# A change to a kernel

A Trainium2 kernel in raw Bass. Each change is traced through the code before it is run; then its result is given, and at the end why.

## The inputs

The reference program's inputs, by name, type and shape:

~~~text
x: float32 [4, 256, 256]
fside_BxSxS_0: float32 [4, 256, 256]
cond_512: float32 [4, 64]
L0_cond_w: float32 [256]
L0_cond_u: float32 [256]
L0_ffn_w_router: float32 [256]
L0_ffn_wq: float32 [256, 2048]
L0_ffn_bq: float32 [2048]
L0_ffn_wk: float32 [256, 1024]
L0_ffn_bk: float32 [1024]
L0_ffn_wv: float32 [256, 1024]
L0_ffn_bv: float32 [1024]
L0_ffn_wo: float32 [2048, 256]
L0_ffn_w_gate: float32 [256, 1024]
L0_ffn_w_up: float32 [256, 1024]
L0_ffn_w_down: float32 [1024, 256]
L0_ffn_ln1_w: float32 [256]
L0_ffn_ln2_w: float32 [256]
L1_cond_w: float32 [256]
L1_cond_u: float32 [256]
L1_ffn_gate_w: float32 [256, 64]
L1_ffn_bias: float32 [64]
L1_ffn_w_gate: float32 [64, 256, 96]
L1_ffn_w_up: float32 [64, 256, 96]
L1_ffn_w_down: float32 [64, 96, 256]
L1_ffn_ws_gate: float32 [256, 96]
L1_ffn_ws_up: float32 [256, 96]
L1_ffn_ws_down: float32 [96, 256]
L2_cond_w: float32 [256]
L2_cond_u: float32 [256]
L2_ffn_gate_w: float32 [8, 256]
L2_ffn_w_up: float32 [704, 256]
L2_ffn_w_gate: float32 [704, 256]
L2_ffn_w_down: float32 [256, 704]
L2_ffn_up_A: float32 [8, 16, 256]
L2_ffn_up_B: float32 [8, 704, 16]
L2_ffn_gate_A: float32 [8, 16, 256]
L2_ffn_gate_B: float32 [8, 704, 16]
L2_ffn_down_A: float32 [8, 16, 704]
L2_ffn_down_B: float32 [8, 256, 16]
L3_cond_w: float32 [256]
L3_cond_u: float32 [256]
L3_ffn_w_gating: float32 [2, 256, 1024]
L3_ffn_w_linear: float32 [1024, 256]
~~~

## The kernel

This version passes the check below. Parts that the changes do not touch are left out, as marked.

~~~python
from contextlib import ExitStack
import numpy as np
import concourse.bass as bass
import concourse.mybir as mybir
F32, BF16, U32, I32, I16 = (mybir.dt.float32, mybir.dt.bfloat16, mybir.dt.uint32, mybir.dt.int32, mybir.dt.int16)
F32R = mybir.dt.float32r
ALU = mybir.AluOpType
ACT = mybir.ActivationFunctionType
AX = mybir.AxisListType
P = 128
B, T, C = 4, 256, 256
N = B * T
CT = C // P
NT = N // P
TD = 64
LAYERS = 4
CHUNK = 512
NCH = N // CHUNK
# ... lines 19 to 25 left out
E1, K1, F1, G1, KG1 = 64, 6, 96, 8, 4
CAP = 2 * (2 * 128 * K1 // E1)
SLOTS = E1 * CAP
ST = SLOTS // P
GE = 8
NG = E1 // GE
GS = GE * CAP
GT = GS // P
ROW = C + E1
HALF = P // 2
RUN4 = 7 * CAP
RUN_PIECE = ((0, 0), (1, CAP)), ((1, 2 * CAP + 16), (2, 3 * CAP + 16)), ((2, 4 * CAP + 32), (3, 5 * CAP + 32))
# ... lines 38 to 43 stand in the diff
F3 = 1024
F3T = F3 // P
E4_MIN = 2.0 ** -6
E4_NAN = 2.0 ** 119.15
E4_TOP = 2.0 ** 128 / 465.0
K_ID, K_IOTA, K_DESC = 0, P, P + N
K_CAUS = K_DESC + N
# ... lines 51 to 53 left out
K_EM = K_JM + 1 + B
K_PL = K_EM + ST * E1
K_W = K_PL + 2 * GE
# ... lines 57 to 59 left out
EUK_MAX = float(np.exp(np.float32(30.0)))
DEN_MIN = 1e-8
GAIN_MIN = 2.0 ** -40
def build(nc, I, out):
    ctx = ExitStack()
    with ctx:
# ... lines 66 to 68 left out
        def S(name):
            if name not in sems:
                sems[name] = ctx.enter_context(nc.semaphore(name))
            return sems[name]
        xT, kT, ekT, ekvT, cT = (sb(n, [P, CT, N]) for n in ("xT", "kT", "ekT", "ekvT", "cT"))
# ... lines 74 to 91 left out
        bank = [ctx.enter_context(nc.psum_tensor(f"bank{i}", [P, CHUNK], F32)) for i in range(8)]
        scratch = nc.dram_tensor("token_rows", [N + 1, ROW], F32, kind="Internal").ap()
        pair_weights = nc.dram_tensor("pair_weights", [2, N], F32, kind="Internal").ap()
        ident = const[:, K_ID:K_ID + P]
        iota = const[:, K_IOTA:K_IOTA + N]
        desc = const[:, K_DESC:K_DESC + N]
# ... lines 98 to 103 left out
        def at(off, *dims, rows=P, buf=None):
            buf = arena if buf is None else buf
            n = int(np.prod(dims))
            assert off + n <= (AC if buf is arena else A2), (off, dims)
            v = buf[0:rows, off:off + n]
            if len(dims) == 2:
                v = v.rearrange("p (a b) -> p a b", b=dims[1])
            if len(dims) == 3:
                v = v.rearrange("p (a b c) -> p a b c", b=dims[1], c=dims[2])
            return v
# ... lines 114 to 130 left out
        wbat = at(o, CT, B * B); o += CT * B * B
        scr = at(o, T, rows=B); m8a = at(o + 256, 8, rows=B); o += 264
# ... lines 133 to 135 left out
        GW = GE * (2 * CT * F1 + C)
        ring = [dict(gu=at(i * GW, GE, CT, 2 * F1), d=at(i * GW + 2 * GE * CT * F1, GE, C, rows=F1)) for i in range(2)]
        o = 2 * GW
        xg = at(o, XRING, ROW)
        sc1, sb1, tm1, mk1, w1 = (at(o + i * 512, NT, E1) for i in range(5))
        hi4, lo4 = at(o + 2560, 64, 4), at(o + 2816, 64, 4)
        hi2, mi2, lo2 = (at(o + 3072 + 128 * i, 64, 2) for i in range(3)); zrow = at(o + 3456, ROW, rows=1); o += XRING * ROW
        XW = GS + HALF - CAP
# ... lines 144 to 150 stand in the diff
        gw1 = at(4096, CT, E1, buf=arena2)
        wsg, wsu = at(4224, CT, F1, buf=arena2), at(4416, CT, F1, buf=arena2)
        wsd = at(4608, C, rows=F1, buf=arena2)
        bias1 = at(4864, E1, buf=arena2)
        gs1, m8b = at(o, NT, G1), at(o + 64, NT, 8); o += 256
        gmk = at(o + 256, 64); o += 384
        m8c = at(o, NT, 8); o += 192
        ws1, wr1 = at(o, NT), at(o + 8, NT); o += 16
        vhalf = at(o, CAP); v48 = at(o + CAP, CAP, rows=E1); o += 2 * CAP
        tokf, toki, wslot = at(o, ST), at(o + ST, ST), at(o + 2 * ST, ST); o += 3 * ST
        m8d = at(o, 8, rows=E1); o += 8
# ... lines 162 to 168 left out
        zu, zg = at(o, N), at(o + N, N); o += 2 * N
        lbuf = [at(512 * i, 512, buf=arena2) for i in range(8)]
        mtb = at(9728, N // 2, rows=2 * E2).bitcast(BF16)
        gw2 = wrb[:, 0:CT * E2].rearrange("p (a b) -> p a b", b=E2)
        spread2 = wrb[0:2 * E2, CT * E2:CT * E2 + 3 * P // 2].bitcast(BF16).rearrange("p (i c) -> p i c", i=3)
        cw8 = at(3072, T, rows=2 * B, buf=arena2)
# ... lines 175 to 180 stand in the diff
        assert o <= AC, o
        c8 = wA[:, 0, :].bitcast(BF16).rearrange("p (a b) -> p a b", a=CT)
        mg3, tmp3 = wB, wD
# ... lines 184 to 207 left out
        def _(sp):
            sp.dma_start(kT[:, 0, :], I["kT"][:, 0, :]).then_inc(S("k0_in"), 16)
            sp.dma_start(condb[:], I["cond"].rearrange("(o b) t -> o b t", o=1).to_broadcast([P, B, TD])).then_inc(S("vec_cond_in"), 16)
# ... lines 211 to 214 left out
            sp.dma_start(wrb[:], I["w_router"].rearrange("(o c) -> o c", o=1).to_broadcast([P, C])).then_inc(S("const_in"), 16)
# ... lines 216 to 225 left out
            for dst, name in ((gw1, "gate_w1"), (wsg, "ws_gate"), (wsu, "ws_up"), (wsd, "ws_down")):
                sp.dma_start(dst, I[name]).then_inc(S("small1_in"), 16)
            sp.dma_start(bias1, I["bias1"].rearrange("(o c) -> o c", o=1).to_broadcast([P, E1])).then_inc(S("small1_in"), 16)
            sp.wait_ge(S("scatter0_done"), 4)
            sp.wait_ge(S("x1_ready"), 4)
            def experts(g):
# ... lines 232 to 234 left out
                e = slice(g * GE, (g + 1) * GE)
                for h in range(2):
                    half = slice(h * GE // 2, (h + 1) * GE // 2)
                    sp.dma_start(r["gu"][:, half], I["w_gateup1"][:, e][:, half]).then_inc(S(f"ring{g % 2}_in"), 16)
# ... lines 239 to 245 stand in the diff
            sp.wait_ge(S("w1_ready"), 1)
            sp.dma_start(scratch[0:N, C:ROW].rearrange("(t p) c -> p t c", p=P), w1).then_inc(S("rows_out"), 16)
            for g in range(2, NG):
                experts(g)
            sp.wait_ge(S("ffn1_done"), NG - 1)
            for dst, name in ((gw2, "gate_w2"), (wug2, "w_upgate2"), (aup, "up_A"), (aga, "gate_A"), (bup, "up_B"), (bga, "gate_B")):
                sp.dma_start(dst, I[name]).then_inc(S("w2a_in"), 16)
# ... lines 253 to 261 left out
            sp.dma_start(pair_weights.rearrange("k (b t) -> (k b) t", b=B), cw8).then_inc(S("cw_out"), 16)
            sp.wait_ge(S("cw_out"), 16)
            for k in range(2):
                sp.dma_start((c1b, c2b)[k], pair_weights[k:k + 1, :].to_broadcast([P, N])).then_inc(S("cw_in"), 16)
            sp.wait_ge(S("ratio_ready"), LAYERS - 1)
# ... lines 267 to 276 left out
        def _(pool):
            steps = [0]
            def step(ins):
                steps[0] += 1
                ins.then_inc(S("pool_step"), 1)
                pool.wait_ge(S("pool_step"), steps[0])
# ... lines 283 to 289 stand in the diff
                last = g.memset(xgT[i][:, :, GS:XW], 0.0)
            last.then_inc(S("pads_ready"), 1)
            pool.wait_ge(S("toki_ready"), 1)
# ... lines 293 to 301 left out
            for it in range(NCH * H2T):
                ch, f = divmod(it, H2T)
                su, t1, c1, t2, c2, mix = l2bufs(it)
                cc = slice(ch * CHUNK, (ch + 1) * CHUNK)
                r1, r2 = rows2(it, 0), rows2(it, 1)
                pool.wait_ge(S("h2_ready"), 2 * it + 1)
                g.tensor_tensor(c1[r1], t1[r1], c1b[r1, cc], ALU.mult).then_inc(S("ch_ready"), 1)
# ... lines 309 to 317 left out
                g.tensor_tensor(mix[r1], c1[r1], c2[r1], ALU.add).then_inc(S("ch_ready"), 1)
        @block.scalar
        def _(act):
            steps = [0]
            def step(ins):
                steps[0] += 1
                ins.then_inc(S("act_step"), 1)
                act.wait_ge(S("act_step"), steps[0])
            s = nc.scalar
            def euk(l):
                for ct in range(CT):
# ... lines 329 to 331 left out
                    else:
                        if l == 1:
                            act.wait_ge(S("num0_done"), 2 * ct + 2)
                        else:
                            act.wait_ge(S("quot_terms"), 2 * CT * (l - 2) + ct + 1)
                        s.activation(wD[:, ct, :], kT[:, ct, :], ACT.Exp, bias=u).then_inc(S("euk_ready"), 1)
            def scaled(l, kind):
                for ct in range(CT):
# ... lines 340 to 342 left out
                    elif (l, kind) == (2, 0):
                        act.wait_ge(S("c0_ready"), B)
                    else:
                        act.wait_ge(S("ratio_ready"), l - 2 + kind if l == 3 else 1)
# ... lines 347 to 362 left out
            def gate(l):
                for ct in range(CT):
# ... lines 365 to 368 left out
                    s.activation(cT[:, ct, :], xT[:, ct, :], ACT.Sigmoid).then_inc(S("sig_ready"), 1)
            def gate2():
                for i in range(4):
# ... lines 372 to 374 left out
                    s.activation(cT[:, ct, cc], xT[:, ct, cc], ACT.Sigmoid).then_inc(S("sig_ready"), 1)
            def gate3(ch):
                cc = slice(ch * CHUNK, (ch + 1) * CHUNK)
                act.wait_ge(S("x3_ready"), 2 * ch + 2)
                s.activation(cT[:, :, cc], xT[:, :, cc], ACT.Sigmoid).then_inc(S("sig3_ready"), 1)
            def gate_up3(it):
# ... lines 381 to 384 left out
                s.copy(g3[h], bank[2 * h][:]).then_inc(S("g3_ready"), 1)
                if pair >= 2:
                    act.wait_ge(S("prod3"), pair - 1)
                s.copy(u3[pair % 2][:, h, :], bank[2 * h + 1][:]).then_inc(S("u3_ready"), 1)
# ... lines 389 to 408 left out
            for j in range(4):
                act.wait_ge(S("ctr0_done"), j + 1)
                s.copy(ctok0[:, 2 * j:2 * j + 2, :], bank[1 + j][:].rearrange("p (a c) -> p a c", a=2)).then_inc(S("ctok0_ready"), 1)
            euk(1)
            scaled(2, 0)
            for j in range(2):
                act.wait_ge(S("ohT_done"), j + 1)
                s.copy(onehotT[:, 4 * j:4 * j + 4, :], bank[6 + j][:].rearrange("p (a c) -> p a c", a=4)).then_inc(S("ohT_ready"), 1)
# ... lines 417 to 424 left out
            for j in range(2):
                act.wait_ge(S("qkv_done"), 7 + j)
                s.copy(vtok[:, 4 * j:4 * j + 4, :], bank[6 + j][:].rearrange("p (a c) -> p a c", a=4)).then_inc(S("v_ready"), 1)
            for j in range(6):
                act.wait_ge(S("qkT_done"), j + 1)
                s.copy(qkT[:, 4 * j:4 * j + 4, :], bank[j][:].rearrange("p (a c) -> p a c", a=4)).then_inc(S("qkT_ready"), 1)
# ... lines 431 to 437 left out
            for j in range(4):
                act.wait_ge(S("probT_done"), j + 1)
                s.copy(probT[:, 4 * j:4 * j + 4, :], bank[4 + j][:].rearrange("p (a c) -> p a c", a=4)).then_inc(S("probT_ready"), 1)
            for j in range(4):
                act.wait_ge(S("pv_done"), j + 1)
                s.copy(oT0[:, 4 * j:4 * j + 4, :], bank[j][:].rearrange("p (a c) -> p a c", a=4)).then_inc(S("oT0_ready"), 1)
# ... lines 444 to 450 left out
            s.activation(sc1, bank[4][:].rearrange("p (a c) -> p a c", a=NT), ACT.Sigmoid).then_inc(S("score1"), 1)
            scaled(2, 1)
            for j in range(4):
                act.wait_ge(S("ctr1_done"), j + 1)
                s.copy(ctok1[:, 2 * j:2 * j + 2, :], bank[j][:].rearrange("p (a c) -> p a c", a=2)).then_inc(S("ctok1_ready"), 1)
            act.wait_ge(S("picked1"), 1)
            for t in range(NT):
                last = s.activation(tm1[:, t, :], w1[:, t, :], ACT.Copy, scale=1 / 2.5, accum_out=ws1[:, t:t + 1])
            last.then_inc(S("ws1_ready"), 1)
            act.wait_ge(S("wr1_ready"), 1)
# ... lines 461 to 463 left out
            for j in range(2):
                act.wait_ge(S("shg_done"), j + 1)
                s.activation(shg[:, j * CHUNK:(j + 1) * CHUNK], bank[5 + 2 * j][0:F1, :], ACT.Silu).then_inc(S("shg_ready"), 1)
            def rows_in(g):
                for ct in range(CT):
# ... lines 469 to 471 left out
                    s.copy(xgT[g % 2][:, ct, 0:GS], bank[6 + ct][:, 0:GS]).then_inc(S("xgT_ready"), 1)
# ... lines 473 to 478 left out
            def hidden_copy(g, j):
# ... lines 480 to 482 left out
                s.copy(h1[:, RUN4 * j:RUN4 * j + 8 * CAP].rearrange("f (e c) -> f e c", c=2 * CAP)[:, :, 0:CAP],
                       bank[4 + j][0:F1, 0:4 * HALF].rearrange("f (e c) -> f e c", c=HALF)[:, :, 0:CAP]).then_inc(S("h1_ready"), 1)
# ... lines 485 to 519 left out
            def z2_copy(i):
                j, z = divmod(i, 2)
                act.wait_ge(S("z2_done"), i + 1)
                s.copy((zu, zg)[z][:, j * CHUNK:(j + 1) * CHUNK], bank[Z2_BANK[i]][:]).then_inc(S("z2_read"), 1)
            def mask_copy(n, dst):
                act.wait_ge(S("mb2_done"), n + 1)
# ... lines 526 to 534 stand in the diff
            mask_copy(0, m1b[:, halves[0]])
            for it in range(NCH * H2T):
                su, t1, c1, t2, c2, mix = l2bufs(it)
                bu = bank[2 * (it % 2)]
                for k in range(2):
                    if it == NCH * H2T - 1 and k:
# ... lines 541 to 545 left out
                    if it == 0 and k == 0:
                        mask_copy(2, m2b[:, halves[0]])
                        mask_copy(3, m1b[:, halves[1]])
# ... lines 549 to 555 left out
            for it in range(NCH * F3T):
# ... lines 557 to 563 left out
                if it == F3T + 3:
                    for ct in range(CT):
                        act.wait_ge(S("down3_done"), F3T // 2)
                        s.copy(y3[ct], bank[6 + ct][:]).then_inc(S("y3_ready"), 1)
            for ct in range(CT):
                act.wait_ge(S("down3_done"), F3T)
                act.wait_ge(S("out_ready"), ct + 1)
                s.copy(y3[ct], bank[4 + ct][:]).then_inc(S("y3_ready"), 1)
        @block.vector
        def _(dve):
            steps = [0]
            def step(ins):
                steps[0] += 1
                ins.then_inc(S("dve_step"), 1)
                dve.wait_ge(S("dve_step"), steps[0])
# ... lines 579 to 599 left out
            def back_again(l, kind, ct):
                buf = (den_buf, num_buf)[kind][l]
                for b in range(B):
                    x = back(buf, ct, b, 0, T)
                    v.tensor_tensor_scan(x, dec[:, 2 * l + ct, b:b + 1].to_broadcast([P, T]), x, ends[:, kind, ct, b:b + 1],
                                         ALU.mult, ALU.add).then_inc(S(("den_scans", "num_scans")[kind]), 1)
            def den(l, ct):
                dve.wait_ge(S("euk_ready"), CT * l + ct + 1)
                dve.wait_ge(S("den_scans"), 8 * l + 4 * ct + 4)
                last = v.scalar_tensor_tensor(den_buf[l][:, ct, :], wD[:, ct, :], EUK_MAX, den_buf[l][:, ct, :], ALU.min, ALU.add)
                if ct == CT - 1:
                    last.then_inc(S("den_ready"), 1)
            def num_own(l, ct):
                v.scalar_tensor_tensor(wD[:, ct, :], wD[:, ct, :], EUK_MAX, kT[:, ct, :], ALU.min, ALU.mult).then_inc(S("num_own"), 1)
            def num(l, ct):
# ... lines 615 to 631 stand in the diff
                    dve.wait_ge(S("sig_ready"), 2 * l + ct + 1)
                    v.tensor_tensor(cT[:, ct, :], cT[:, ct, :], ratio[l % 2][:, ct, :], ALU.mult).then_inc(S("c_ready"), 1)
            for ct in range(CT):
# ... lines 635 to 643 left out
            step(v.tensor_scalar(tf[:], tf[:], 1.0, None, ALU.add))
            step(v.reciprocal(tf[:], tf[:]))
            step(v.tensor_scalar(dsc[:], tf[:], 0.5, 0.5, ALU.mult, ALU.add))
            step(v.tensor_scalar(nosc[:], tf[:], -0.2, -0.8, ALU.mult, ALU.add))
# ... lines 648 to 652 left out
            for ct in range(CT):
# ... lines 654 to 656 left out
                if ct == 0:
# ... lines 658 to 661 left out
                    v.engine_nop().then_inc(S("gain_ready"), 1)
# ... lines 663 to 699 left out
            for b in range(B):
                v.tensor_scalar(onehot[:, b * T:(b + 1) * T], bank[5][:, 0:T], jrank, ofbatch[:, b:b + 1],
                                ALU.is_equal, ALU.mult).then_inc(S("onehot_ready"), 1)
# ... lines 703 to 709 left out
            def sumsq(x, c):
                step(v.tensor_tensor(sq, x, x, ALU.mult))
                step(v.reduce_sum(col0[:, c:c + 1], sq, AX.X))
                v.tensor_scalar(col0[:, c:c + 1], col0[:, c:c + 1], 1.0 / C, 1e-6, ALU.mult, ALU.add).then_inc(S("ssq0"), 1)
# ... lines 714 to 727 left out
            for j in range(6):
# ... lines 729 to 736 left out
                v.tensor_tensor(qk[:, 4 * j:4 * j + 4, :], rot_a.rearrange("p (h c) -> p h c", h=4),
                                rot_b.rearrange("p (h c) -> p h c", h=4), ALU.add).then_inc(S("qk_ready"), 1)
# ... lines 739 to 741 left out
            def att_peak(j):
# ... lines 743 to 745 left out
                v.tensor_scalar(m, m, -float(1 / np.sqrt(HD)), None, ALU.mult).then_inc(S("att_max"), 1)
            def att_share(j):
# ... lines 748 to 751 left out
                v.tensor_tensor(a, a, m.unsqueeze(2).to_broadcast([P, 4, P]), ALU.mult).then_inc(S("att_ready"), 1)
# ... lines 753 to 789 left out
            for i in range(4):
# ... lines 791 to 793 left out
                v.tensor_tensor(xx, xx, bank[i][:], ALU.add).then_inc(S("x1_ready"), 1)
# ... lines 795 to 817 left out
            for t in range(NT):
                last = v.match_replace(gs1[:, t, :], m8b[:, t, :], gs1[:, t, :], PICKED)
            step(last)
            step(v.tensor_scalar(gmk, gs1.rearrange("p t g -> p (t g)"), PICKED, None, ALU.not_equal))
            step(v.scalar_tensor_tensor(tm1.rearrange("p t (g e) -> p (t g) e", g=G1), gmk.unsqueeze(2).to_broadcast([P, 64, 8]), LOW, s8,
                                        ALU.mult, ALU.add))
            for t in range(NT):
# ... lines 825 to 827 left out
            for t in range(NT):
                last = v.match_replace(tm1[:, t, :], m8c[:, t, :], tm1[:, t, :], PICKED)
            step(last)
            early_late = "p (i h) e -> p h i e"
            v.tensor_scalar(mk1.rearrange(early_late, h=2), tm1.rearrange("p (h i) e -> p h i e", h=2), PICKED, None,
                            ALU.is_equal).then_inc(S("mk1_ready"), 1)
# ... lines 834 to 853 stand in the diff
            step(v.tensor_scalar(tokf.rearrange("p (g t) -> p t g", t=GT), bank[4][:, 0:ST].rearrange("p (t g) -> p t g", t=GT),
                                 -1.0, float(N), ALU.mult, ALU.add))
            v.tensor_copy(toki.bitcast(U32), tokf).then_inc(S("toki_ready"), 1)
            def shared_product(j):
                dve.wait_ge(S("shg_ready"), j + 1)
                dve.wait_ge(S("shu_done"), j + 1)
                cc = slice(j * CHUNK, (j + 1) * CHUNK)
                v.tensor_tensor(shg[:, cc], shg[:, cc], bank[j][0:F1, :], ALU.mult).then_inc(S("shh_ready"), 1)
            back_again(2, 0, 0)
# ... lines 863 to 865 left out
            back_again(2, 0, 1)
# ... lines 867 to 872 left out
            def slot_onehot(g, t):
# ... lines 874 to 876 left out
                v.tensor_scalar(onehot1[:, t, :], iota, tokf[:, i:i + 1], None, ALU.is_equal).then_inc(S("onehot1_ready"), 1)
            def slot_rest(g, t):
                i = g * GT + t
                dve.wait_ge(S("outw_ready"), i + 1)
                v.tensor_tensor(rows1[:, i % RRING, 1, :], outw[:, t, :], rows1[:, i % RRING, 0, :].bitcast(F32),
                                ALU.subtract).then_inc(S("rows1_ready"), 1)
            def mask_spreads():
# ... lines 884 to 888 left out
                v.tensor_tensor(spread2[:, 1, :], spread2[:, 2, :], spread2[:, 0, :], ALU.subtract).then_inc(S("spread2_ready"), 1)
            for g in range(NG):
# ... lines 891 to 909 left out
                if g == 3:
                    forth(3, 0, 1)
                    back_again(3, 0, 1)
                if g == 4:
                    newton(2, 1)
                    quotient(2)
# ... lines 916 to 919 left out
                if g == 6:
                    back_again(3, 1, 0)
                    forth(3, 1, 1)
                if g == 7:
                    num_own(3, 0)
# ... lines 925 to 934 stand in the diff
                if g == 2:
                    back_again(3, 0, 0)
                if g == 3:
                    newton(2, 0)
                if g == 5:
                    forth(3, 1, 0)
                if g == 6:
                    back_again(3, 1, 1)
# ... lines 943 to 945 left out
            dve.wait_ge(S("ratio_ready"), 2)
            for ct in range(CT):
                for ch in range(NCH):
                    cc = slice(ch * CHUNK, (ch + 1) * CHUNK)
                    dve.wait_ge(S("scat1_done"), ST - 1 + ct)
                    v.tensor_tensor(xT[:, ct, cc], xT[:, ct, cc], bank[2 * ct + ch][:], ALU.add).then_inc(S("x2_ready"), 1)
                for ch in range(NCH):
                    cc = slice(ch * CHUNK, (ch + 1) * CHUNK)
# ... lines 954 to 962 stand in the diff
            v.tensor_copy(v16.rearrange("p h (k b) -> p b h k", b=B), v82.rearrange("p (b h) k -> p b h k", h=2)[:, :, :, 0:2])
            for t in range(NT):
                last = v.max_index(i82[:, t, :].bitcast(U32), v82[:, t, :], lg2[:, t, :])
            step(last)
            step(v.tensor_copy(i82f, i82.bitcast(U32)))
            for k in range(2):
# ... lines 969 to 980 stand in the diff
            v.tensor_tensor(zu1[:, c0], zu[:, c0], bank[6][:], ALU.mult).then_inc(S("zm_ready"), 1)
            v.tensor_tensor(zg1[:, c0], zg[:, c0], bank[6][:], ALU.mult).then_inc(S("zm_ready"), 1)
            dve.wait_ge(S("exp2"), 1)
            step(v.reciprocal(soft8[:, 2:3], soft8[:, 1:2]))
            v.tensor_scalar(cw8, cw8, soft8[:, 2:3], None, ALU.mult).then_inc(S("cw2_ready"), 1)
# ... lines 986 to 991 stand in the diff
                dve.wait_ge(S("mb2_ready"), 4)
                if k == 0:
                    v.tensor_tensor(zu1[:, c1], zu[:, c1], m1b[:, c1], ALU.mult).then_inc(S("zm_ready"), 1)
# ... lines 995 to 998 left out
            def cond3(ch, part):
                cc = slice(ch * CHUNK, (ch + 1) * CHUNK)
                c, m, t = cT[:, :, cc], mg3[:, :, cc], tmp3[:, :, cc]
# ... lines 1002 to 1008 left out
                if part == 2:
                    step(v.tensor_tensor(low3[:, :, cc], t, m, ALU.subtract))
                    step(v.tensor_scalar(nan3, low3[:, :, cc], E4_NAN, 0.0, ALU.mult, ALU.mult))
                    v.tensor_tensor(c8[:, :, cc], low3[:, :, cc], nan3, ALU.add).then_inc(S("c8_ready"), 1)
            def round_weights(i, part):
                raw, dst = ((wA, wg3[:, 0, :]), (wB, wg3[:, 1, :]), (wC, wl3))[i]
# ... lines 1015 to 1023 left out
                if part == 3:
                    step(v.tensor_scalar(grid, raw, E4_NAN, 0.0, ALU.mult, ALU.mult))
                    if len(dst.shape) == 3:
                        dst = dst.rearrange("p a b -> p (a b)")
# ... lines 1028 to 1036 left out
            def masked_down(ch):
# ... lines 1038 to 1043 left out
                v.tensor_tensor(d1, d1, d2, ALU.add).then_inc(S("dm2_ready"), 1)
            def add2(ch):
                for ct in range(CT):
                    dve.wait_ge(S("y2_done"), ch + 1)
                    xx = xT[:, ct, ch * CHUNK:(ch + 1) * CHUNK]
                    v.tensor_tensor(xx, xx, bank[4 + ct][:], ALU.add).then_inc(S("x3_ready"), 1)
            for it in range(NCH * H2T):
# ... lines 1051 to 1075 left out
                if it == H2T + 1:
                    v.engine_nop().then_inc(S("w3_ready"), 1)
# ... lines 1078 to 1082 left out
            def out3(ch):
                for ct in range(CT):
# ... lines 1085 to 1087 left out
                    v.tensor_tensor(r3[ct], xT[:, ct, ch * CHUNK:(ch + 1) * CHUNK], y3[ct], ALU.add).then_inc(S("out_ready"), 1)
            LAST = NCH * F3T // 2 - 1
            def hidden3(pair, h):
# ... lines 1091 to 1094 left out
                first = v.tensor_tensor(a, gg3[pair % 2][:, one, :], u3[pair % 2][:, one, :], ALU.mult)
                if h:
                    first.then_inc(S("prod3"), 1)
# ... lines 1098 to 1130 left out
        def _(pe):
            mm, tr = nc.tensor.matmul, nc.tensor.transpose
# ... lines 1133 to 1144 left out
            for j in range(4):
# ... lines 1146 to 1151 left out
                mm(bank[j][:], ident, ratio[1][:, ct, cc], start=False, stop=True).then_inc(S("den0_done"), 1)
            for j in range(4):
# ... lines 1154 to 1159 left out
                mm(bank[4 + j][:], ident, wD[:, ct, cc], start=False, stop=True).then_inc(S("num0_done"), 1)
# ... lines 1161 to 1200 left out
            for j in range(8):
# ... lines 1202 to 1204 left out
                for ct in range(CT):
                    last = mm(bank[j][:], hT0[:, ct, :], w[:, ct, cc * CHUNK:(cc + 1) * CHUNK], start=False, stop=(ct == CT - 1),
                              skip_group_check=True)
# ... lines 1208 to 1213 left out
            for j in range(4):
# ... lines 1215 to 1217 left out
                for i in range(4):
                    h = 4 * j + i
                    last = mm(bank[j][:, i * P:(i + 1) * P], qkT[:, h, :], qkT[:, NH + h // 2, :], start=False, stop=True,
                              skip_group_check=True)
# ... lines 1222 to 1262 left out
            for ct in range(CT):
                pe.wait_ge(S("c_ready"), ct + 1)
                for ch in range(NCH):
                    last = mm(bank[4][64 * ch:64 * ch + 64, :], gw1[:, ct, :], cT[:, ct, ch * CHUNK:(ch + 1) * CHUNK],
                              start=(ct == 0), stop=(ct == CT - 1), skip_group_check=True)
# ... lines 1268 to 1270 left out
            for q in range(NT // 2):
                last = tr(bank[5][:, q * P:(q + 1) * P], sc1.rearrange("p t e -> p (t e)")[:, q * P:(q + 1) * P], ident)
            last.then_inc(S("scoreT1_done"), 1)
            tokens_to_rows([1, 2, 3], 1, 2)
            pe.wait_ge(S("mk1_ready"), 1)
# ... lines 1276 to 1299 stand in the diff
            def rows_in(g):
                pe.wait_ge(S(f"gather{g % 4}"), 16 * GT * (g // 4 + 1))
                if g == 0:
# ... lines 1303 to 1305 left out
                for t in range(GT):
                    i = g * GT + t
                    for ct in range(CT):
                        last = tr(bank[6 + ct][:, t * P:(t + 1) * P], xg[:, i % XRING, ct * P:(ct + 1) * P], ident)
# ... lines 1310 to 1395 left out
            def z2(i, ct):
                j, z = divmod(i, 2)
                last = mm(bank[Z2_BANK[i]][:], (aup, aga)[z][:, ct, :], cT[:, ct, j * CHUNK:(j + 1) * CHUNK],
# ... lines 1399 to 1418 stand in the diff
                    elif z == 0:
                        mm(bank[2 * (it % 2)][:], wug2[:, ct, 10 * P:11 * P], cT[:, ct, ch * CHUNK:(ch + 1) * CHUNK],
                           start=(ct == 0), stop=False, skip_group_check=True)
            def lora2(it, k, z):
# ... lines 1423 to 1426 left out
                dst = bank[2 * (it % 2)][64 * (1 - z):64 * (2 - z), :] if tail2(it) else bank[2 * (it % 2) + z][:]
                last = mm(dst, (bup, bga)[z][:, f * P:f * P + fw],
                          ((zu1, zg1), (zud, zgd))[k][z][:, ch * CHUNK:(ch + 1) * CHUNK], start=False, stop=True, skip_group_check=True)
# ... lines 1430 to 1477 left out
            def idle3(n):
                pe.wait_ge(S("u3_ready"), NCH * F3T)
                for _ in range(n):
                    mm(bank[0][:], wl3[:, 0, 0:P], c8[:, 0, 0:CHUNK], start=True, stop=True)
            def down3(pair):
# ... lines 1483 to 1488 left out
                for h in range(2):
                    f = 2 * p + h
                    if h and pair == NCH * F3T // 2 - 1:
# ... lines 1492 to 1496 left out
                last.then_inc(S("down3_done"), 1)
            NI = NCH * H2T
            pe.wait_ge(S("w2a_in"), 96)
# ... lines 1500 to 1511 stand in the diff
                last = tr(bank[7][0:2 * E2, i * P:(i + 1) * P], oh2[:, i, :], ident)
            last.then_inc(S("ohT2_done"), 1)
            pe.wait_ge(S("z2_read"), 1)
            for h in range(2):
                last = tr(bank[5][0:2 * B, h * P:(h + 1) * P], v16[:, h, :], ident)
            last.then_inc(S("vT2_done"), 1)
            for i in range(4):
                last = tr(bank[4][0:2 * E2, i * P:(i + 1) * P], oh2[:, 4 + i, :], ident)
            last.then_inc(S("ohT2_done"), 1)
            base2(1, 0)
# ... lines 1522 to 1525 left out
            base2(1, 1)
            lora2(0, 0, 0)
# ... lines 1528 to 1534 stand in the diff
            gu2(0, 1)
            pe.wait_ge(S("mb2_ready"), 1)
            z2(2, 0)
            z2(2, 1)
            pe.wait_ge(S("zm_ready"), 4)
            z2(3, 0)
            z2(3, 1)
# ... lines 1542 to 1560 left out
            for pair in range(NCH * F3T // 2):
                if 2 * pair + 5 < NCH * F3T:
# ... lines 1563 to 1565 left out
                else:
                    idle3(6 if pair == NCH * F3T // 2 - 2 else 4)
                down3(pair)
                if 2 * pair + 5 < NCH * F3T and pair < 2:
                    gu3(2 * pair + 5)
def constants():
    k = np.zeros((P, K_W), np.float32)
# ... lines 1573 to 1579 stand in the diff
    tab = np.concatenate([np.cos(ang), -np.sin(ang), np.sin(ang)], axis=1)
    k[:, K_TAB:K_TAB + 2 * TABW] = tab.reshape(2, P, TABW).transpose(1, 0, 2).reshape(P, -1)
    k[:, K_JM] = p % TOP + 1
    k[:, K_JM + 1:K_JM + 1 + B] = (p[:, None] // TOP == np.arange(B)[None, :])
    slot = np.arange(SLOTS).reshape(ST, P)
    k[:, K_EM:K_PL] = (slot[:, :, None] // CAP == np.arange(E1)).transpose(1, 0, 2).reshape(P, -1)
    k[:, K_PL:K_PL + GE] = (p[:, None] % GE == np.arange(GE))
    k[:, K_PL + GE:] = (p[:, None] // GE == np.arange(GE))
    return k
def kernel(**inp):
    import concourse.bacc as bacc
    from concourse.bass_utils import run_bass_kernel_spmd
    a = {n: np.asarray(x) for n, x in inp.items()}
    def halves(w):
        return np.ascontiguousarray(w.reshape(-1, P, w.shape[1]).transpose(1, 0, 2))
# ... lines 1595 to 1636 left out
~~~

## The check

Each version is built for the chip and then run in the instruction-level simulator with its race detector on. The run must end, and the outputs must be finite and agree with the reference within bounds. A version can fail by a data race, a semaphore race, a deadlock, NaN or inf, wrong values, a read of memory that it has not written, or a refusal by the build. The simulator fills memory that was never written with NaN and refuses most reads of bytes that still belong to an earlier tile.

## Change 1, to the kernel above

~~~diff
--- before.py
+++ after.py
@@ -38,6 +38,7 @@
 XRING = 12
 RRING = 4
 LOW = -1e30
+LATE = 1024.0
 E2, R2, H2 = 8, 16, 704
 H2T = (H2 + P - 1) // P
 H2W = [min(P, H2 - i * P) for i in range(H2T)]
@@ -144,7 +145,8 @@
         xgT = [at(o + CT * XW * i, CT, XW) for i in range(2)]; ctok1 = at(o, NT, C); o += 2 * CT * XW
         outw = at(o, GT, C); o += 768
         shg = at(o, N, rows=F1)
-        val1 = at(o + N, CHUNK); v96 = at(o + N + CHUNK, 2 * CAP, rows=E1); spreadv = at(o + N + CHUNK + 2 * CAP, GE, CAP, rows=E1)
+        val1 = at(o + N, CHUNK + CAP); vlate = at(o + N + CHUNK + CAP, CAP, rows=E1)
+        spreadv = at(o + N + CHUNK + 2 * CAP, GE, CAP, rows=E1)
         wsel = at(o + N, GT, E1); o += 2 * N
         sg1 = at(o, GE // 2, F1); o += GE // 2 * F1
         h1 = at(o, 2 * CAP * GE - CAP, rows=F1); o += 2 * CAP * GE - CAP
@@ -175,6 +177,7 @@
         m1b, m2b, c1b, c2b = (at(o + N * i, N) for i in range(4)); o += 4 * N
         zu1, zud, zg1, zgd = (at(o + N * i, N) for i in range(4)); o += 4 * N
         lg2, v82, i82, i82f = (at(4736 + 64 * i, NT, E2) for i in range(4))
+        lgT = c1b[:, 0:CHUNK]
         oh2 = at(o, NT, 2 * E2); o += NT * 2 * E2
         v16 = at(o, 2, 2 * B); soft8 = at(o + 4 * B, 4, rows=2 * B); o += 32
         wl3 = at(4096, F3T * C // 2, buf=arena2).bitcast(BF16).rearrange("p (a b) -> p a b", b=C)
@@ -239,7 +242,7 @@
                 sp.dma_start(r["d"], I["w_down1"][:, e, :]).then_inc(S(f"ring{g % 2}_in"), 16)
             experts(0)
             experts(1)
-            sp.wait_ge(S("zrow_ready"), 1)
+            sp.wait_ge(S("zeros_ready"), 1)
             sp.dma_start(scratch[N:N + 1, :], zrow).then_inc(S("rows_out"), 16)
             sp.wait_ge(S("ctok1_ready"), 4)
             sp.dma_start(scratch[0:N, 0:C].rearrange("(t p) c -> p t c", p=P), ctok1).then_inc(S("rows_out"), 16)
@@ -283,7 +286,8 @@
             g = nc.gpsimd
             pool.wait_ge(S("scatter0_done"), 4)
             pool.wait_ge(S("x1_ready"), 4)
-            g.memset(zrow, 0.0).then_inc(S("zrow_ready"), 1)
+            g.memset(zrow, 0.0).then_inc(S("zeros_ready"), 1)
+            g.memset(val1[0:E1, CHUNK:CHUNK + CAP], 0.0).then_inc(S("zeros_ready"), 1)
             g.memset(h1, 0.0).then_inc(S("pads_ready"), 1)
             pool.wait_ge(S("rows_out"), 48)
             for i in range(2):
@@ -526,9 +530,13 @@
                 s.copy(dst, bank[M2_BANK[n]][:]).then_inc(S("mb2_ready"), 1)
             halves = slice(0, CHUNK), slice(CHUNK, N)
             z2_copy(0)
+            for ch in range(NCH):
+                r = slice(64 * ch, 64 * ch + E2)
+                act.wait_ge(S("logit2_done"), 1)
+                s.copy(lgT[r], bank[4][r, :]).then_inc(S("rows2_copied"), 1)
             z2_copy(1)
             act.wait_ge(S("ohT2_done"), 2)
-            s.copy(mtb[:, halves[1]], bank[4][0:2 * E2, :]).then_inc(S("mtb1_ready"), 1)
+            s.copy(mtb[:, halves[1]], bank[4][0:2 * E2, :]).then_inc(S("rows2_copied"), 1)
             act.wait_ge(S("max2"), 1)
             s.activation(cw8, bank[5][0:2 * B, 0:T], ACT.Exp, bias=soft8[:, 0:1], accum_out=soft8[:, 1:2]).then_inc(S("exp2"), 1)
             act.wait_ge(S("zm_ready"), 2)
@@ -615,17 +623,20 @@
                 dve.wait_ge(S("num_own"), CT * l + ct + 1)
                 dve.wait_ge(S("num_scans"), 8 * l + 4 * ct + 4)
                 v.tensor_tensor(num_buf[l][:, ct, :], num_buf[l][:, ct, :], wD[:, ct, :], ALU.add).then_inc(S("quot_terms"), 1)
-            def newton(l, ct):
+            def newton(l, ct, parts=(0, 1)):
                 y, t = ratio[l % 2][:, ct, :], den_buf[l][:, ct, :]
                 dve.wait_ge(S("guess_ready"), l + 1)
-                step(v.scalar_tensor_tensor(t, t, DEN_MIN, y, ALU.max, ALU.mult))
-                v.scalar_tensor_tensor(t, t, -2.0, y, ALU.add, ALU.mult).then_inc(S("quot_terms"), 1)
-            def quotient(l):
+                if 0 in parts:
+                    step(v.scalar_tensor_tensor(t, t, DEN_MIN, y, ALU.max, ALU.mult))
+                if 1 in parts:
+                    v.scalar_tensor_tensor(t, t, -2.0, y, ALU.add, ALU.mult).then_inc(S("quot_terms"), 1)
+            def quotient(l, first=0, end=B):
                 dve.wait_ge(S("quot_terms"), 2 * CT * l)
-                for b in range(B):
+                for b in range(first, end):
                     last = v.scalar_tensor_tensor(ratio[l % 2][:, :, b * T:(b + 1) * T], num_buf[l][:, :, b * T:(b + 1) * T],
                                                   nosc[:, b:b + 1], den_buf[l][:, :, b * T:(b + 1) * T], ALU.mult, ALU.mult)
-                last.then_inc(S("ratio_ready"), 1)
+                if end == B:
+                    last.then_inc(S("ratio_ready"), 1)
             def cond(l):
                 dve.wait_ge(S("ratio_ready"), l)
                 for ct in range(CT):
@@ -834,20 +845,22 @@
             dve.wait_ge(S("mk1_ready"), 1)
             v.tensor_tensor(w1.rearrange("p (h i) e -> p h i e", h=2), mk1.rearrange(early_late, h=2),
                             scores, ALU.mult).then_inc(S("picked1"), 1)
-            def take(dst, src):
-                for r in range(CAP // 8):
-                    step(v.max(dst[:, 8 * r:8 * r + 8], src))
-                    if r < CAP // 8 - 1:
-                        step(v.match_replace(src, dst[:, 8 * r:8 * r + 8], src, 0.0))
             dve.wait_ge(S("mT_done"), 1)
-            step(v.tensor_tensor(val1, bank[6][:], desc[:, 0:CHUNK], ALU.mult))
-            take(vhalf, val1)
-            v.tensor_copy(v96[:, 0:CAP], vhalf[0:E1, :])
-            v.tensor_copy(v96[:, CAP:2 * CAP], vhalf[E1:P, :])
-            dve.wait_ge(S("ws1_ready"), 1)
-            step(v.reciprocal(wr1, ws1))
-            v.engine_nop().then_inc(S("wr1_ready"), 1)
-            take(v48, v96)
+            v.tensor_tensor(val1[:, 0:CHUNK], bank[6][:], desc[:, 0:CHUNK], ALU.mult)
+            dve.wait_ge(S("mT_done"), 2)
+            dve.wait_ge(S("zeros_ready"), 2)
+            step(v.tensor_tensor(val1[E1:P, CHUNK:CHUNK + CAP], bank[7][E1:P, 0:CAP], iota[E1:P, 0:CAP], ALU.subtract))
+            for r in range(CAP // 8):
+                step(v.max(vhalf[:, 8 * r:8 * r + 8], val1))
+                if r < CAP // 8 - 1:
+                    step(v.match_replace(val1, vhalf[:, 8 * r:8 * r + 8], val1, 0.0))
+                if r == 1:
+                    dve.wait_ge(S("ws1_ready"), 1)
+                    step(v.reciprocal(wr1, ws1))
+                    v.engine_nop().then_inc(S("wr1_ready"), 1)
+            step(v.tensor_copy(vlate, vhalf[E1:P, :]))
+            step(v.scalar_tensor_tensor(vlate, vhalf[0:E1, :], 0.0, vlate, ALU.is_equal, ALU.mult))
+            step(v.scalar_tensor_tensor(v48, vlate, LATE, vhalf[0:E1, :], ALU.mult, ALU.add))
             v.tensor_tensor(spreadv, v48.unsqueeze(1).to_broadcast([E1, GE, CAP]), ingroup.unsqueeze(2).to_broadcast([E1, GE, CAP]),
                             ALU.mult).then_inc(S("v48_ready"), 1)
             dve.wait_ge(S("slotT_done"), 1)
@@ -925,10 +938,10 @@
                     num_own(3, 1)
                 for t in range(GT - 1):
                     slot_onehot(g, t)
+                if g == 0:
+                    back_again(2, 1, 0)
                 for t in range(GT):
                     slot_rest(g, t)
-                if g == 0:
-                    back_again(2, 1, 0)
                 if g == 1:
                     num_own(2, 0)
                     num_own(2, 1)
@@ -954,9 +967,11 @@
                     dve.wait_ge(S("sig_ready"), 2 * CT + 2 * ct + ch + 1)
                     v.tensor_tensor(cT[:, ct, cc], cT[:, ct, cc], ratio[0][:, ct, cc], ALU.mult).then_inc(S("c_ready"), 1)
             newton(3, 0)
-            newton(3, 1)
-            dve.wait_ge(S("logit2_done"), 1)
-            step(v.tensor_copy(lg2, bank[4][:, 0:NT * E2].rearrange("p (t e) -> p t e", e=E2)))
+            newton(3, 1, (0,))
+            dve.wait_ge(S("logit2_done"), 2)
+            for ch in range(NCH):
+                last = v.tensor_copy(lg2[:, 4 * ch:4 * ch + 4, :], bank[4 + 3 * ch][:, 0:4 * E2].rearrange("p (t e) -> p t e", e=E2))
+            step(last)
             for t in range(NT):
                 last = v.max(v82[:, t, :], lg2[:, t, :])
             step(last)
@@ -969,12 +984,13 @@
                 last = v.tensor_tensor(oh2[:, :, k * E2:(k + 1) * E2], i82f[:, :, k:k + 1].to_broadcast([P, NT, E2]),
                                        iota[:, 0:E2].unsqueeze(1).to_broadcast([P, NT, E2]), ALU.is_equal)
             last.then_inc(S("oh2_ready"), 1)
-            quotient(3)
+            newton(3, 1, (1,))
             dve.wait_ge(S("ohT2_done"), 1)
             v.tensor_copy(mtb[:, 0:CHUNK], bank[7][0:2 * E2, :]).then_inc(S("mtb_ready"), 1)
             dve.wait_ge(S("vT2_done"), 1)
             step(v.reduce_max(soft8[:, 0:1], bank[5][0:2 * B, 0:T], AX.X))
             v.tensor_scalar(soft8[:, 0:1], soft8[:, 0:1], -1.0, None, ALU.mult).then_inc(S("max2"), 1)
+            quotient(3, 0, 2)
             c0 = slice(0, CHUNK)
             dve.wait_ge(S("z2_read"), 2)
             dve.wait_ge(S("mb2_done"), 1)
@@ -986,6 +1002,7 @@
             dve.wait_ge(S("mb2_done"), 2)
             v.tensor_tensor(zud[:, c0], zu[:, c0], bank[7][:], ALU.mult).then_inc(S("zm_ready"), 1)
             v.tensor_tensor(zgd[:, c0], zg[:, c0], bank[7][:], ALU.mult).then_inc(S("zm_ready"), 1)
+            quotient(3, 2)
             def second_half_masked(k):
                 c1 = slice(CHUNK, N)
                 dve.wait_ge(S("z2_read"), 4)
@@ -1276,24 +1293,30 @@
             for i in range(NT // 2):
                 last = tr(bank[6][:, i * P:(i + 1) * P], mk1[:, 2 * i:2 * i + 2, :].rearrange("p h e -> p (h e)"), ident)
             last.then_inc(S("mT_done"), 1)
+            for i in range(NT // 2):
+                last = mm(bank[7][E1:P, 0:CAP], mk1[:, 2 * i, :], iota[:, 1:2].to_broadcast([P, CAP]),
+                          start=(i == 0), stop=(i == NT // 2 - 1), skip_group_check=True)
+            last.then_inc(S("mT_done"), 1)
             def shared_gate(j):
                 for ct in range(CT):
                     last = mm(bank[5 + 2 * j][0:F1, :], wsg[:, ct, :], cT[:, ct, j * CHUNK:(j + 1) * CHUNK], start=(ct == 0), stop=(ct == CT - 1))
                 last.then_inc(S("shg_done"), 1)
+            def shared_up(j):
+                for ct in range(CT):
+                    last = mm(bank[j][0:F1, :], wsu[:, ct, :], cT[:, ct, j * CHUNK:(j + 1) * CHUNK], start=(ct == 0), stop=(ct == CT - 1))
+                last.then_inc(S("shu_done"), 1)
+            shared_gate(0)
+            pe.wait_ge(S("ctok1_ready"), 4)
+            shared_up(0)
             pe.wait_ge(S("wr1_ready"), 1)
-            shared_gate(0)
+            shared_gate(1)
             pe.wait_ge(S("v48_ready"), 1)
             pe.wait_ge(S("score1"), 1)
             for t in range(GT):
                 last = mm(bank[4][:, t * NG:(t + 1) * NG], spreadv.rearrange("e g c -> e (g c)")[:, t * P:(t + 1) * P], ofgroup,
                           start=True, stop=True)
             last.then_inc(S("slotT_done"), 1)
-            shared_gate(1)
-            pe.wait_ge(S("ctok1_ready"), 4)
-            for j in range(2):
-                for ct in range(CT):
-                    last = mm(bank[j][0:F1, :], wsu[:, ct, :], cT[:, ct, j * CHUNK:(j + 1) * CHUNK], start=(ct == 0), stop=(ct == CT - 1))
-                last.then_inc(S("shu_done"), 1)
+            shared_up(1)
             def shared_down(ct, ch):
                 pe.wait_ge(S("shh_ready"), 2)
                 mm(bank[2 * ct + ch][:], wsd[:, ct * P:(ct + 1) * P], shg[:, ch * CHUNK:(ch + 1) * CHUNK], start=True, stop=False)
@@ -1399,20 +1422,26 @@
                           start=(ct == 0), stop=(ct == CT - 1), skip_group_check=True)
                 if ct == CT - 1:
                     last.then_inc(S("z2_done"), 1)
-            def logits2(half):
-                for i in range(4 * half, 4 * half + 4):
-                    for ct in range(CT):
-                        last = mm(bank[4][:, i * E2:(i + 1) * E2], cT[:, ct, i * P:(i + 1) * P], gw2[:, ct, :],
-                                  start=(ct == 0), stop=(ct == CT - 1), skip_group_check=True)
-                if half:
+            def logits2(ct):
+                for ch in range(NCH):
+                    last = mm(bank[4][64 * ch:64 * ch + E2, :], gw2[:, ct, :], cT[:, ct, ch * CHUNK:(ch + 1) * CHUNK],
+                              start=(ct == 0), stop=(ct == CT - 1), skip_group_check=True)
+                if ct:
                     last.then_inc(S("logit2_done"), 1)
+            def logits2_turned():
+                pe.wait_ge(S("rows2_copied"), 2)
+                for i in range(4):
+                    for ch in range(NCH):
+                        r = slice(64 * ch, 64 * ch + E2)
+                        last = tr(bank[4 + 3 * ch][:, i * E2:(i + 1) * E2], lgT[r, i * P:(i + 1) * P], ident[r, r])
+                last.then_inc(S("logit2_done"), 1)
             def spread_mask(n, kind, half):
                 pe.wait_ge(S("spread2_ready"), 1)
                 mm(bank[M2_BANK[n]][:], spread2[:, kind, :], mtb[:, half * CHUNK:(half + 1) * CHUNK],
                    start=True, stop=True).then_inc(S("mb2_done"), 1)
-            def base2(it, z):
+            def base2(it, z, cts=range(CT)):
                 ch, f = divmod(it, H2T)
-                for ct in range(CT):
+                for ct in cts:
                     if not tail2(it):
                         mm(bank[2 * (it % 2) + z][:], wug2[:, ct, z * 5 * P + f * P:z * 5 * P + (f + 1) * P], cT[:, ct, ch * CHUNK:(ch + 1) * CHUNK],
                            start=(ct == 0), stop=False, skip_group_check=True)
@@ -1500,12 +1529,17 @@
             pe.wait_ge(S("c_ready"), 3)
             z2(0, 0)
             z2(1, 0)
-            for half in range(2):
-                pe.wait_ge(S("c_ready"), 5 + half)
-                logits2(half)
-                z2(half, 1)
+            pe.wait_ge(S("c_ready"), 4)
+            logits2(0)
+            pe.wait_ge(S("c_ready"), 5)
+            z2(0, 1)
+            pe.wait_ge(S("c_ready"), 6)
+            logits2(1)
+            z2(1, 1)
             pe.wait_ge(S("x2_ready"), 4)
-            base2(0, 0)
+            base2(0, 0, (0,))
+            logits2_turned()
+            base2(0, 0, (1,))
             base2(0, 1)
             pe.wait_ge(S("oh2_ready"), 1)
             for i in range(4):
@@ -1528,7 +1562,7 @@
             lora2(0, 0, 1)
             lora2(1, 0, 0)
             lora2(1, 0, 1)
-            pe.wait_ge(S("mtb1_ready"), 1)
+            pe.wait_ge(S("rows2_copied"), 3)
             spread_mask(2, 2, 0)
             pe.wait_ge(S("exp2"), 1)
             spread_mask(3, 0, 1)
@@ -1573,7 +1607,7 @@
     p = np.arange(P)
     k[:, K_ID:K_ID + P] = np.eye(P)
     k[:, K_IOTA:K_IOTA + N] = np.arange(N)
-    k[:, K_DESC:K_DESC + N] = N - np.arange(N) - CHUNK * (p[:, None] >= E1)
+    k[:, K_DESC:K_DESC + N] = (N - np.arange(N) - CHUNK * (p[:, None] >= E1)) / np.where(p[:, None] < E1, 1.0, LATE)
     k[:, K_CAUS:K_CAUS + P] = np.where(p[None, :] <= p[:, None], 0.0, -1e30)
     inv = (np.float32(1.0) / np.float32(10000.0) ** (np.arange(0, HD, 2, dtype=np.float32) / np.float32(HD))).astype(np.float32)
     ang = np.arange(T, dtype=np.float32)[:, None] * inv
~~~

### Trace

1. Hunks in order.
   - `LATE = 1024.0` is new.
   - `val1` grows to 560 columns, and `vlate` takes the next 48. `v96` goes.
   - `lgT = c1b[:, 0:CHUNK]`.
   - `zrow_ready` becomes `zeros_ready`, and Pool adds a memset of `val1[0:E1, 512:560]`.
   - ACT adds two copies of bank 4 rows into `lgT`. `mtb1_ready` becomes the third `rows2_copied`.
   - `newton` and `quotient` gain parts.
   - Slot selection is one pass with `vhalf`, bank 7 and `vlate`.
   - `back_again(2, 1, 0)` moves before `slot_rest`.
   - The `lg2` copy reads banks 4 and 7. `newton(3,1)` part 1 and `quotient(3)` move later.
   - PE adds a count into `bank[7][E1:P, 0:CAP]`. `shared_gate(0)` (bank 5) and `shared_up(0)` (bank 0) move above the `wr1_ready` wait.
   - `logits2` makes rows, and `logits2_turned` transposes them.
   - The late rows of `desc` are divided by 1024.

2. Space. CAP = 2*(2*128*6//64) = 48. Relative to `o + N`, `val1` is 0..560, `vlate` 560..608, and `spreadv` 608..992, inside the 1024 that `o += 2 * N` leaves. No overlap inside the block.

3. Is every byte of `val1` written before `v.max`? Columns 0..511 come from bank 6. Rows 64..127 of columns 512..559 come from bank 7 minus iota, and rows 0..63 come from the Pool memset. `dve.wait_ge(S("zeros_ready"), 2)` covers the memset. SP waits for 1. Core 0 serves both memsets, `zrow` first, so the second cannot complete before the first. That is ordered.

4. Are the values right? `mk1[:, 2*i, :]` is the early tile i, since mk1 index 2i+h equals tm1 index 4h+i. Four products with ones (`iota[:, 1:2]` = 1) give the early count n of each expert on rows 64..127.
   - The added columns are n, n-1, ... for j = 0..47. Late marks are (512-t)/1024, from 0.5 down to 1/1024.
   - For n = 5 the late row sorts to 5,4,3,2,1 and then the late tokens. The early row has five values of 513..1024 and then zeros. `is_equal 0.0` admits the late values from position 5, and times 1024 gives 512-t, the old value.
   - For n = 0, columns 0,-1,... stay behind the zeros. For n = 60, all 48 values are placeholders and the early row is full.
   - Rounds r = 0..5 make 48 values, and each dependent pair is in `step`. The arithmetic holds.

5. Operands. The count has M = 64 at output partition 64, a legal column tile, with K = 128. The subtract has one PSUM input. The `vlate` operations have both SBUF inputs from partition 0. These are legal.

6. Bank 7: can `shared_gate(1)` (rows 0..95) overwrite the count before DVE reads it? The DVE subtract is in `step`, and `wr1_ready` rises only after r == 1. PE executes `pe.wait_ge(S("wr1_ready"), 1)` before `shared_gate(1)`. The wait that stayed above that call closes this.

7. Bank 5: `shared_gate(0)` writes `bank[5][0:F1, :]`, all 512 columns. It used to follow `pe.wait_ge(S("wr1_ready"), 1)`. What else uses bank 5 then?
   - PE writes the transposed scores there: `tr(bank[5][:, q*P:(q+1)*P], sc1...)`, then `scoreT1_done`. Column q*128 + h*64 + e at partition p is the raw score of token h*512 + q*128 + p.
   - DVE later runs `v.tensor_tensor(w1.rearrange(...), mk1..., scores, ALU.mult).then_inc(S("picked1"), 1)`. That needs raw scores with tokens on partitions.
   - `sc1` holds experts on partitions, so it cannot be `scores`. `sb1` is presumably the biased form (its write is not printed), and `tm1` has been masked and marked. No printed line copies bank 5 to SBUF.
   - The definition of `scores` is left out (lines 795 to 817). Of the named places, only bank 5 fits the layout and contents.

8. Which order exists between that read and the new write? DVE writes `mk1`, increments `mk1_ready`, waits for it itself, then issues the multiply.
   - PE passes the same `mk1_ready` >= 1, then issues four transposes into bank 6, four count products into bank 7, and at once `shared_gate(0)` into bank 5.
   - The diff shows the whole run, lines 1276 on, with no wait on `picked1`, `ws1_ready` or `wr1_ready` before it. Both sides therefore start from one event and nothing joins them.
   - The old wait closed this: `wr1_ready` follows `ws1_ready`, which ACT raises after `act.wait_ge(S("picked1"), 1)`.
   - The next PE wait, `ctok1_ready` >= 4, comes after `shared_gate(0)`, and the ACT copies behind it precede ACT's wait for `picked1`. It helps neither way.
   - The Trainium skill's PSUM page says the hardware does not arbitrate between a TensorE write and a VectorE read on one bank and quadrant, whatever the addresses. This would be a bank 5 race, on partitions 0..95.

9. `shared_up(0)` writes bank 0 after `ctok1_ready` 4, so the ACT reads of banks 0..3 are complete. `shared_up(1)` comes later still. `shg_done` and `shu_done` keep order j = 0, 1. Nothing there waits in a cycle: ACT's ctok1 copies need only transposes that PE issued earlier.

10. Second router. c_ready 3,4,5,6 stand for (ct,ch) = (0,0),(0,1),(1,0),(1,1).
    - `logits2(0)` waits for 4, `z2(0,1)` for 5, and `logits2(1)` for 6. The two `ch` outputs lie in quadrants 0 and 2 of bank 4, so their start flags do not meet.
    - `logit2_done` 1 releases the ACT copies, and `rows2_copied` 2 releases the transposes, so bank 4 is rewritten after it is read.
    - The two row tiles (0 and 64) write banks 4 and 7, not one bank. `ident[r, r]` starts on the data's partition.
    - Tile 4*ch+i of `lg2` is token block ch*512 + i*128, as before. DVE waits for `logit2_done` 2.

11. `lgT` in `c1b`: the `c1b` DMA follows `cw_out`, thus `cw2_ready`, `exp2`, `max2`, and the DVE work behind `logit2_done` 2. PE's reads of `lgT` have ended. The third `rows2_copied` is by ACT in order, so `spread_mask(2, 2, 0)` waits for the right copy.

12. `newton(3, 1, (1,))` follows part 0, which was stepped. `quotient` waits for quot_terms 12, which that call completes. Only the call with end == B raises `ratio_ready`, so SP's wait for 3 still covers all four batches. At g = 0, `back_again` moves only across `slot_rest`, and no count changes.

13. Weighing. The selection arithmetic, the new router and the split quotient all close. What remains is bank 5: `shared_gate(0)` is no longer ordered after the DVE multiply that reads `scores`. It rests on the unseen definition of `scores`, though layout and the former wait both point to bank 5. The forecast is that the race detector reports PE's write of bank 5 against that DVE read.

Verdict before the run: it fails with a data race (chance of passing: 27 in 100).

### Result

The version failed with a data race.

~~~text
PsumBankConflict: PSUM bank conflict (core 0): PE WRITE(bank5) and the earlier DVE READ(bank5) both use PSUM bank 5, partitions 0-31, and nothing orders them: the earlier instruction is DVE instruction #267 and engine PE is only synchronized with DVE instructions through #266.
Prior Instruction I-1507 : DVE TensorTensor wait:S[mk1_ready]>=1 out=[dt.float32@arena_set+12288:[[20640, 128], [1, 512]]] in=[dt.float32@arena_set+11776:[[20640, 128], [64, 2], [128, 4], [1, 64]], dt.float32@bank5_set:[[512, 128], [64, 2], [128, 4], [1, 64]]] op=AluOpType.mult  update:S[picked1]++1
Current Instruction I-2648 :  PE Matmult out=[dt.float32@bank5_set:[[512, 96], [1, 512]]] in=[dt.float32@cT_set:[[2048, 128], [1, 512]], dt.float32@early_set+4224:[[5120, 128], [1, 96]]] start_tensor_calc=True stop_tensor_calc=False tile_size=(128, 128) tile_position=(0, 0) 
~~~

## Trying a fix

Step 8 found this fault. DVE instruction #267 is the multiply that raises `picked1`; PE, synchronized only through #266, writes `bank[5][0:F1, :]` in `shared_gate(0)`. PE must wait for `picked1` >= 1 there; restoring the later `wr1_ready` wait would undo the intended move.

~~~diff
--- before.py
+++ after.py
@@ -1306,4 +1306,5 @@
                     last = mm(bank[j][0:F1, :], wsu[:, ct, :], cT[:, ct, j * CHUNK:(j + 1) * CHUNK], start=(ct == 0), stop=(ct == CT - 1))
                 last.then_inc(S("shu_done"), 1)
+            pe.wait_ge(S("picked1"), 1)
             shared_gate(0)
             pe.wait_ge(S("ctok1_ready"), 4)
~~~

The multiply itself raises `picked1`, so its read of bank 5 ends before PE writes. It needs only `mk1_ready` and earlier scores, and PE issues their producers before the new wait, so no cycle forms. Counts and space stay unchanged. The remaining risk is a fault hidden until now, in the moved scan, bank 7 or the second router, where left-out lines matter; the printed orders there appear to close. Chance of passing: 82 in 100.

The patched version passed the check.

The pass confirms that the missing order was against the multiply, and shows no second fault; the patched version was not run on a chip. The patch cures the fault with the multiply's own increment and keeps `shared_gate(0)` above the `wr1_ready` wait. It gives up the overlap with the multiply of `shared_gate(0)`, and of `shared_up(0)`, which stands behind the new wait in PE's order. The try is wrong in that PE issues both producers: `mk1_ready` is raised by DVE. PE has already waited for it before the new wait, so still no cycle forms. Issuing `shared_up(0)` first, with the new wait between the two, looks possible too, but was not run.

## Why change 1 failed

The deciding rule is that a TensorE write and a VectorE access to one bank and quadrant must be ordered. The check enforces it, and the Trainium skill's PSUM page states it: the hardware raises an error, and colliding reads mostly return wrong data. Before the change, the chain from `picked1` through `ws1_ready` to `wr1_ready` protected bank 5. On a chip, the new products can also replace scores not yet read (not run).

The trace in hindsight. Step 8 decided it, with the bank taken from step 7. Step 7 is false in "No printed line copies bank 5 to SBUF": `s.copy(qkT[:, 4 * j:4 * j + 4, :], bank[j][:]...)` does so at j = 5, and the `shg` activation reads `bank[5 + 2 * j]` at j = 0. True is only that no printed line copies the scores out. Step 2 is too broad in "No overlap inside the block": `wsel = at(o + N, GT, E1)` lies on the first 192 columns of `val1`, as it did before the change; only `val1`, `vlate` and `spreadv` are disjoint. Step 5 is too broad in "The `vlate` operations have both SBUF inputs from partition 0": that holds for the two `scalar_tensor_tensor` calls, while the copy into `vlate` has one input, `vhalf[E1:P, :]`, from partition 64, and is legal too.

That `scores` is bank 5 was inferred, since its definition is left out; the message confirms it, with the strides 64, 128 and 1 that fit the layout in step 7. Step 11 rests on the unprinted wait for `cw2_ready`. The patched version keeps the count, the new router and the split quotient, so the simulator accepts them there.

To carry over. When a matmul that writes a PSUM bank is moved above a semaphore wait, find every earlier read or write of that bank, in the quadrants that the matmul writes, on another engine, and check that a wait before the matmul still covers its completion, directly or through a chain.
